# A change to a kernel

A Trainium2 kernel in raw Bass. Each change is traced through the code before it is run; then its result is given, and at the end why.

## The inputs

From the reference program:

~~~python
kernel_name = 'mk_xattn_ffn_d2_seqx_r4_6aefb0'
~~~

The reference program's inputs, by name, type and shape:

~~~text
x: float32 [8, 112, 256]
ctx_1024: float32 [8, 375, 256]
mask_SxS2_fk0: float32 [112, 375]
L0_xattn_w_q: float32 [256, 256]
L0_xattn_b_q: float32 [256]
L0_xattn_w_kv: float32 [256, 512]
L0_xattn_b_kv: float32 [512]
L0_xattn_w_out: float32 [256, 256]
L0_xattn_b_out: float32 [256]
L0_ffn_centroids: float32 [8, 256]
L0_ffn_Wp: float32 [256, 256]
L0_ffn_bp: float32 [256]
L0_ffn_W1: float32 [8, 256, 1024]
L0_ffn_b1: float32 [8, 1024]
L0_ffn_W2: float32 [8, 1024, 256]
L0_ffn_b2: float32 [8, 256]
L1_xattn_Wq: float32 [256, 256]
L1_xattn_Wkv: float32 [512, 256]
L1_xattn_Wout: float32 [256, 256]
L1_ffn_w1: float32 [1024, 256]
L1_ffn_conv_w: float32 [1024, 1, 3]
L1_ffn_conv_b: float32 [1024]
L1_ffn_w2: float32 [256, 1024]
~~~

## The kernel

This version passes the check below. Parts that the changes do not touch are left out, as marked.

~~~python
import concourse.bass as bass
from concourse import mybir
from contextlib import ExitStack
F32 = mybir.dt.float32
F32R = mybir.dt.float32r
BF16 = mybir.dt.bfloat16
I32 = mybir.dt.int32
U32 = mybir.dt.uint32
ALU = mybir.AluOpType
ACT = mybir.ActivationFunctionType
AX = mybir.AxisListType
B, S, D = 8, 112, 256
# ... lines 13 to 16 left out
T = B * S
DC = D // 128
HALF = T // 2
E, F = 8, 1024
# ... lines 21 to 24 left out
NT = (2 * T + E * 127) // 128
# ... lines 26 to 29 left out
            ins = nc.tensor.matmul(out, a, b, start=first and k == 0 and n == 0,
                                   stop=last and k == len(w) - 1 and n == 2)
    return ins
def xattn_ffn_kernel(nc, x, ctx, mask, w_q0, b_q0, w_kv0, b_kv0, w_out0, b_out0, centroids, w_p, b_p,
                     w_1, b_1, w_2, b_2, w_q1, w_kv1, w_out1, w_up, conv_w, conv_b, w_down, out):
    main = ExitStack()
    scope = [main]
    def sb(name, shape, dt=F32):
        return scope[-1].enter_context(nc.sbuf_tensor(name, shape, dt))
    def pb(name, shape=(128, 512), dt=F32):
        return scope[-1].enter_context(nc.psum_tensor(name, list(shape), dt))
    phase_sems = []
    def sem(name):
        phase_sems.append(nc.alloc_semaphore(name))
        return phase_sems[-1]
    def end_phase():
        nc.clear_and_free_semaphores(list(phase_sems))
        phase_sems.clear()
# ... lines 48 to 54 stand in the diff
        ident = sb("ident", [128, 128])
        ones = sb("ones", [128, 128])
        xn = sb("xn", [S, B, D])
        w_ud = sb("w_ud", [128, 2 * D * FC])
# ... lines 59 to 65 stand in the diff
        cen = sb("cen", [E, D])
        b1_nat = sb("b1_nat", [E * FC, 128])
        w_raw = sb("w_raw", [128, 4, DC, D])
        mask_sb = sb("mask_sb", [S, SK])
        w2_all = sb("w2_all", [128, E, FC * D])
        b1_t = sb("b1_t", [128, E, FC])
        cen_s = sb("cen_s", [E, 4])
        cen_c = sb("cen_c", [E, D])
        cen_t = sb("cen_t", [128, DC, E])
        cen_t2 = sb("cen_t2", [128, DC, E])
        cn = sb("rt_cn", [S, E])
        ncn1 = sb("rt_ncn1", [S, E])
        y_junk = sb("rt_y_junk", [S, D])
        nsq = sb("rt_nsq", [S, B])
        floor = sb("rt_floor", [S, B])
        root = sb("rt_root", [S, B])
        at = 0
# ... lines 83 to 108 left out
                def link(ins):
                    n[0] += 1
                    ins.then_inc(s, 1)
                    eng.wait_ge(s, n[0])
# ... lines 113 to 117 left out
        def attention_layer(tag, scale, sources, transposed, x_from, bias_q, bias_kv, bias_out, mask):
            st = ExitStack()
            scope.append(st)
            with st:
                wr = sb(f"{tag}_wr", [128, 2, 4, DC, D], F32R)
                qz = sb(f"{tag}_qz", [128, 2, 2, DC, T], F32R)
# ... lines 124 to 160 left out
                else:
                    xnt, qp = xh
                    back = w2_flat[0:S, 0:2 * B * D].rearrange("p (j b d) -> p j b d", j=2, b=B)
# ... lines 164 to 181 left out
                back_in = [] if first else [sem(f"{tag}_back_in{i}") for i in range(B)]
# ... lines 183 to 201 left out
                e_out = sem(f"{tag}_e_out")
# ... lines 203 to 301 left out
                with nc.Block() as block:
                    @block.sync
                    def _(sp):
# ... lines 305 to 330 left out
                        if first:
                            load_ctx(1)
                            load_ctx(2)
                            sp.dma_start(wp_x[:, :, 0:D], w_p.rearrange("(c p) n -> p c n", p=128)).then_inc(small_in, 16)
                            sp.dma_start(bp_x[:, 0:D], b_p.rearrange("(o n) -> o n", o=1).broadcast_to([S, D]))\
                                .then_inc(small_in, 16)
                            sp.dma_start(cen[:], centroids).then_inc(small_in, 16)
                            sp.dma_start(b1_nat[:], b_1.rearrange("e (c p) -> (e c) p", p=128)).then_inc(small_in, 16)
                            for b in range(B):
                                if b == 2:
                                    for e in range(2):
                                        load_w2(sp, e, w2_first)
                                keep_context(b)
                                if b + 3 < B:
                                    load_ctx(b + 3)
                            for lo, hi in ((0, 4), (4, 7), (7, B)):
                                sp.wait_ge(y_normal, hi)
                                sp.dma_start(xn_rows.rearrange("(b s) d -> s b d", s=S)[:, lo:hi], xn[:, lo:hi]).then_inc(xn_kept, 16)
                            sp.wait_ge(w2_first, 32)
# ... lines 350 to 355 stand in the diff
                            sp.wait_ge(conv_in, 32)
                    @block.gpsimd
                    def _(pool):
                        g_ = nc.gpsimd
                        def context(b, c):
                            wait_read(pool, "ct", b, c)
                            wait_filled(pool, "k", b - 1, 1)
                            wait_filled(pool, "v", b - 1, 1)
                            pool.wait_ge(ct_kept, 16 * b)
                            g_.tensor_copy(ct_all[:, 0, 0, c, 0:SK], ct_raw[:, c]).then_inc(ct_hi, 1)
                            pool.wait_ge(ct_hi, 2 * (b - 1) + c + 1)
                            g_.tensor_tensor(ct_all[:, 0, 1, c, 0:SK], ct_raw[:, c], ct_all[:, 0, 0, c, 0:SK].bitcast(F32),
                                             ALU.subtract).then_inc(ct_lo, 1)
                        def keys(b, m):
                            wait_read(pool, "k", b, m)
                            if b >= 2:
                                pool.wait_ge(s_filled, 4 * (b - 1))
                            g_.tensor_copy(kp[:, b % 2, 0, m], k_raw[:, m]).then_inc(k_hi, 1)
                            pool.wait_ge(k_hi, 2 * (b - ahead) + m + 1)
                            g_.tensor_tensor(kp[:, b % 2, 1, m], k_raw[:, m], kp[:, b % 2, 0, m].bitcast(F32),
                                             ALU.subtract).then_inc(k_lo, 1)
                        def output(b):
# ... lines 378 to 380 left out
                            g_.tensor_copy(ot[:, 0], ot_raw[:]).then_inc(o_hi, 1)
                            pool.wait_ge(o_hi, b + 1)
                            g_.tensor_tensor(ot[:, 1], ot_raw[:], ot[:, 0].bitcast(F32), ALU.subtract).then_inc(o_lo, 1)
                        def biased(b):
                            wait_read(pool, "bo")
                            pool.wait_ge(xn_out, parts[part_of(b) + 1])
                            g_.tensor_tensor(x_sb[:, b], x_sb[:, b], bo_all[:], ALU.add).then_inc(x_biased, 1)
                        def deviation(n):
                            bs = slice(parts[n], parts[n + 1])
                            pool.wait_ge(mv_out, parts[n + 1])
                            g_.tensor_scalar(var[:, bs], mv[:, bs, 1], LN_EPS, None, ALU.add).then_inc(var_out, 1)
                            pool.wait_ge(var_out, n + 1)
                            g_.tensor_tensor(rstd[:, bs], var[:, bs], power[:, bs], ALU.pow).then_inc(rstd_out, 1)
                        def next_deviation(b):
                            pool.wait_ge(y_mv, b + 1)
                            g_.tensor_scalar(var[:, b:b + 1], mv[:, b, 1:2], LN_EPS, None, ALU.add).then_inc(y_var, 1)
                            pool.wait_ge(y_var, b + 1)
                            g_.tensor_tensor(rstd[:, b:b + 1], var[:, b:b + 1], power[:, 0:1], ALU.pow).then_inc(y_rstd, 1)
                        def next_normal(b):
                            pool.wait_ge(y_rstd, b + 1)
                            g_.tensor_scalar(xn[:, b], x_sb[:, b], mv[:, b, 0:1], rstd[:, b:b + 1], ALU.subtract,
                                             ALU.mult).then_inc(y_normal, 1)
                        def next_quantized(b):
                            pool.wait_ge(h_scale, 2 * b + 2)
                            g_.tensor_scalar(xr[:, b], xn[:, b], rs[:, 0, b:b + 1], NR, ALU.mult, ALU.add).then_inc(h_round, 1)
                            pool.wait_ge(h_round, b + 1)
                            g_.tensor_scalar(xr[:, b], xr[:, b], NR, dq[:, 0, b:b + 1], ALU.subtract, ALU.mult).then_inc(h_quant, 1)
                        def norms(part, lo, hi):
                            pool.wait_ge(y_sq, hi)
                            g_.tensor_scalar(floor[:, lo:hi], nsq[:, lo:hi], 1e-14, None, ALU.max).then_inc(y_floor, 1)
                            pool.wait_ge(y_floor, part + 1)
                            g_.tensor_tensor(root[:, lo:hi], floor[:, lo:hi], power[:, lo:hi], ALU.pow).then_inc(y_root, 1)
                        def load_turned(b):
                            if b >= 2:
                                wait_filled(pool, "k", b - 2, 1)
# ... lines 416 to 431 stand in the diff
                        if first:
                            g_.memset(ct_all[:, 0, :, :, SK:SKP].bitcast(F32), 0.0).then_inc(filled, 1)
                            g_.memset(vx[:, :, :, :, DH:32], 1.0).then_inc(filled, 1)
# ... lines 435 to 444 stand in the diff
                                deviation(steps[t + 2])
                            if g == 0 and 0 < b and b + 2 < B and not first:
                                load_turned(b + 2)
                            if g == 1:
                                if ahead <= b + 1 < B:
                                    keys(b + 1, 0)
                                if b >= 1 and mask is None:
                                    biased(b - 1)
                            if g == 2:
                                if b >= 1:
                                    output(b - 1)
                                if ahead <= b + 1 < B:
                                    keys(b + 1, 1)
                            if g == 3 and b + 2 < B and first:
                                context(b + 2, 0)
                                context(b + 2, 1)
                            if g == 0 and b >= 2:
# ... lines 462 to 466 left out
                            if first and t == 13:
                                pool.wait_ge(cen_ss, 1)
                                g_.tensor_scalar(cen_s[:, 1:2], cen_s[:, 0:1], 1e-14, None, ALU.max).then_inc(cen_pow, 1)
                                pool.wait_ge(cen_pow, 1)
                                g_.tensor_tensor(cen_s[:, 3:4], cen_s[:, 1:2], power[0:E, 0:1], ALU.pow).then_inc(cen_pow, 1)
                                pool.wait_ge(cen_pow, 2)
                                g_.tensor_scalar(cen_s[:, 2:3], cen_s[:, 3:4], 0.95, 1.0, ALU.mult, ALU.min).then_inc(cen_pow, 1)
                            if first and t == 17:
                                pool.wait_ge(cen_turned, 1)
                                g_.tensor_tensor(cen_t2[:], cen_t[:], cen_t[:], ALU.mult).then_inc(cen_sq, 1)
# ... lines 477 to 482 left out
                    def _(act):
# ... lines 484 to 548 left out
                        def exps(t, i):
# ... lines 550 to 556 left out
                            last.then_inc(e_out, 1)
# ... lines 558 to 705 left out
                            for b in range(5, B):
                                next_turned(b)
                                squares(b - 3)
                            for b in range(B - 3, B):
                                squares(b)
                    @block.vector
                    def _(dve):
                        v = nc.vector
                        def moments(n):
                            bs = range(parts[n], parts[n + 1])
                            if x_from is not None:
                                dve.wait_ge(x_in[n], 16)
                            for b in bs:
                                if not first:
                                    dve.wait_ge(added, 2 * b + 2)
                                v.bn_stats(stats[:, b], x_sb[:, b]).then_inc(stats_out, 1)
                            for b in bs:
# ... lines 723 to 729 stand in the diff
                                v.scalar_tensor_tensor(x_sb[:, b], back[:, j, b], share[:, j, b:b + 1], x_sb[:, b],
                                                       ALU.mult, ALU.add).then_inc(added, 1)
                        def normal(n):
                            dve.wait_ge(rstd_out, n + 1)
                            for b in range(parts[n], parts[n + 1]):
                                v.tensor_scalar(xn[:, b], x_sb[:, b], mv[:, b, 0:1], rstd[:, b:b + 1], ALU.subtract,
                                                ALU.mult).then_inc(xn_out, 1)
                        def weight(n, which):
                            dve.wait_ge(w_hi, 2 * n + 2)
                            src = bank("wt", which)[:, 0:DC * D] if transposed else w_raw[:, which].rearrange("p c d -> p (c d)")
                            hi = wr[:, 0, which].rearrange("p c d -> p (c d)")
                            lo = wr[:, 1, which].rearrange("p c d -> p (c d)")
                            if which < 2:
                                for e in range(2):
                                    ins = v.tensor_tensor(by_row_group(lo, e), head_sorted(src, e),
                                                          by_row_group(hi, e).bitcast(F32), ALU.subtract)
                            else:
# ... lines 747 to 949 left out
                    def _(pe):
# ... lines 951 to 1034 left out
                        def scores(t):
# ... lines 1036 to 1043 left out
                            if t:
                                pe.wait_ge(e_out if mask is None else max_out, 2 * t)
# ... lines 1046 to 1051 left out
                        def turned(t, kc):
                            if kc == 0:
                                pe.wait_ge(e_out, 2 * t + 2)
# ... lines 1055 to 1148 left out
                        def next_turned(b):
                            pe.wait_ge(y_normal, b + 1)
                            if b == 0:
                                pe.wait_ge(e_out, 2 * NQ)
# ... lines 1153 to 1266 left out
                        if first:
                            projected(3)
                            next_turned(5)
                            projected(4)
                            next_turned(6)
                            projected(5)
                            projected(6)
                            next_turned(7)
                            projected(7)
            end_phase()
        def experts_phase(next_weights):
            st = ExitStack()
            scope.append(st)
            with st:
                b1_e = sb("b1_e", [128, 2, FC])
                b2_all = sb("b2_all", [128, E, D])
                power = sb("ex_power", [S, 2 * B])
                tick = sb("ex_tick", [1, 1])
# ... lines 1285 to 1293 stand in the diff
                root2 = sb("rt_root2", [S, 2, B])
                chosen = sb("rt_chosen", [S, B + 1, E], BF16)
                earlier = sb("rt_earlier", [S, S], BF16)
                ones_b = sb("rt_ones_b", [S, S], BF16)
                lower = sb("rt_lower", [S, E, E])
                low_tiles = sb("rt_low_tiles", [S, E, E])
                n_tiles = sb("rt_n_tiles", [S, E])
                end_tile = sb("rt_end_tile", [S, E])
                first_tile = sb("rt_first_tile", [S, E])
                at_slot = sb("rt_at_slot", [S, B, E])
                at_pair = sb("rt_at_pair", [S, 2, B, E])
# ... lines 1305 to 1311 stand in the diff
                past = sb("rt_past", [1, NT, E])
                expert_f = sb("rt_expert_f", [1, NT])
                expert = sb("rt_expert", [1, NT], I32)
                w1_s = sb("w1_s", [128, 3, DC, F])
                xg = sb("ex_xg", [128, 3, D])
                xg_t = sb("ex_xg_t", [128, 2, D])
                h_t = sb("ex_h_t", [128, 2, FC, 128])
                y_sb = sb("ex_y_sb", [128, 2, D])
                wsum = sb("wsum", [128, 2])
                wrec = sb("wrec", [128, 2])
                scratch = sb("ex_scratch", [S, 2, B, D])
                at_place = scratch[:, 0, 0:4].rearrange("p b d -> p (b d)").bitcast(BF16).rearrange("p (n i) -> p n i", i=128)
                n_of = 2 * B * (NT + 1)
                tail = scratch[:, 1, 4:B].rearrange("p b d -> p (b d)")
                tile_of = tail[:, 0:n_of].rearrange("p (n i) -> p n i", n=2 * B)
                in_tile = scratch[:, 0, 4:6].rearrange("p b d -> p (b d)")[:, 0:n_of].rearrange("p (n i) -> p n i", n=2 * B)
                row_of = tail[:, n_of:2 * n_of].rearrange("p (n i) -> p n i", n=2 * B)
                hb = [pb(f"ex_h{i}", (128, 1024)) for i in range(2)]
                yb = [pb(f"ex_y{i}") for i in range(2)]
                tb = [pb(f"ex_t{i}") for i in range(2)]
                w2_in = sem("ex_w2_in")
                b2_in = sem("ex_b2_in")
                flat_out = sem("ex_flat_out")
                counted = sem("ex_counted")
                consts_out = sem("ex_consts_out")
                pair_ready = sem("rt_pair_ready")
                root2_ready = sem("rt_root2_ready")
                chosen_out = sem("rt_chosen_out")
                rank_ps = sem("rt_rank_ps")
# ... lines 1341 to 1347 stand in the diff
                xg_ps = sem("ex_xg_ps")
                xg_out = sem("ex_xg_out")
                b1_out = sem("ex_b1_out")
                h_ps = sem("ex_h_ps")
                h_out = sem("ex_h_out")
                e_ps = sem("ex_e_ps")
                e_out = sem("ex_e_out")
                e_stored = [sem(f"ex_e_stored{i}") for i in range(2)]
                ffn_in = sem("ex_ffn_in")
                next_in = sem("ex_next_in")
                ws_out = sem("ex_ws_out")
                ws_ps = sem("ex_ws_ps")
                wq_out = sem("ex_wq_out")
                link_dve = chain("ex_dve_chain")
                with nc.Block() as block:
                    @block.sync
                    def _(sp):
                        for e in range(2, E):
                            load_w2(sp, e, w2_in)
                        sp.dma_start(b2_all[:], b_2.rearrange("(o e) d -> o e d", o=1)
                                     .broadcast_to([128, E, D])).then_inc(b2_in, 16)
                        def load_w1(i):
                            at = sp.value_load(expert[0:1, i:i + 1], min_val=0, max_val=E - 1)
                            sp.dma_start(w1_s[:, i % 3], w_1[bass.ds(at, 1)].rearrange("o (c p) f -> p (o c) f", p=128))\
                                .then_inc(w1_in[i % 3], 16)
                        sp.wait_ge(expert_out, 1)
                        for i in range(NT):
                            if i == 1:
                                sp.dma_start(wu, w_up.rearrange("(c p) k -> p c k", p=128)).then_inc(ffn_in, 16)
                                sp.dma_start(wd, w_down.rearrange("(c p) k -> p c k", p=128)).then_inc(ffn_in, 16)
                            if i == 8:
                                for which in range(4):
                                    sp.dma_start(w_raw[:, which], next_weights[which]).then_inc(next_in, 16)
                                sp.dma_start(mask_sb[:], mask).then_inc(next_in, 16)
# ... lines 1382 to 1389 stand in the diff
                    @block.gpsimd
                    def _(pool):
                        g = nc.gpsimd
                        g.memset(power[:], 0.5).then_inc(flat_out, 1)
                        g.iota(whole["expert_no"][:], pattern=[[0, B], [1, E]], base=0, channel_multiplier=0).then_inc(counted, 1)
                        pool.wait_ge(counted, 1)
                        g.tensor_copy(real["expert_no"][:], whole["expert_no"][:]).then_inc(consts_out, 1)
                        g.memset(earlier[:], 1.0).then_inc(flat_out, 1)
                        g.memset(lower[:], 1.0).then_inc(flat_out, 1)
                        g.memset(ones_b[:], 1.0).then_inc(flat_out, 1)
                        g.memset(chosen[:, B], 0.0).then_inc(flat_out, 1)
                        g.iota(whole["tile_no"][:], pattern=[[1, NT], [0, E]], base=0, channel_multiplier=0).then_inc(counted, 1)
                        g.iota(whole["place_no"][:], pattern=[[1, 128]], base=0, channel_multiplier=0).then_inc(counted, 1)
                        g.iota(whole["row_no"][:], pattern=[[0, 1]], base=0, channel_multiplier=1).then_inc(counted, 1)
                        for j in range(2):
                            g.iota(row_of_i[:, j * B:(j + 1) * B], pattern=[[S, B], [0, NT + 1]], base=0, channel_multiplier=0)\
                                .then_inc(counted, 1)
                        g.iota(tile_of_i[:], pattern=[[0, 2 * B], [1, NT + 1]], base=0, channel_multiplier=0)\
                            .then_inc(counted, 1)
                        pool.wait_ge(flat_out, 5)
                        g.affine_select(out=earlier[:], in_=earlier[:], compare_op=ALU.is_gt, fill=0.0, base=0,
                                        pattern=[[1, S]], channel_multiplier=-1).then_inc(consts_out, 1)
                        g.affine_select(out=lower[:], in_=lower[:], compare_op=ALU.is_ge, fill=0.0, base=0,
                                        pattern=[[1, E], [-1, E]], channel_multiplier=0).then_inc(consts_out, 1)
                        pool.wait_ge(counted, 7)
                        g.tensor_copy(tile_of, tile_of_i[:]).then_inc(consts_out, 1)
                        g.tensor_copy(row_of, row_of_i[:]).then_inc(consts_out, 1)
                        for n in ("tile_no", "place_no", "row_no"):
# ... lines 1418 to 1423 stand in the diff
                            g.indirect_dma_start(out=xg[:, i % 3], out_offset=None, in_=xn_rows[:],
                                                 in_offset=bass.IndirectOffsetOnAxis(ap=source[:, i:i + 1], axis=0))\
                                .then_inc(xg_in[i % 3], 16)
                            if i == 2:
# ... lines 1428 to 1433 stand in the diff
                        a.activation(tick[:], ones[0:1, 0:1], ACT.Gelu)
                        act.wait_ge(expert_out, 1)
                        for i in range(3):
                            at = act.value_load(expert[0:1, i:i + 1], min_val=0, max_val=E - 1)
                            act.dma_start(w1_s[:, i], w_1[bass.ds(at, 1)].rearrange("o (c p) f -> p (o c) f", p=128))\
                                .then_inc(w1_in[i], 16)
                        for i in range(NT):
                            act.wait_ge(b1_out, i + 1)
                            if i >= 2:
                                act.wait_ge(e_ps, i - 1)
                            for f in range(FC):
                                if f % 4 == 0:
                                    act.wait_ge(h_ps, 2 * i + f // 4 + 1)
                                last = a.activation(h_t[:, i % 2, f], hb[i % 2][:, f * 128:(f + 1) * 128], ACT.Gelu,
                                                    bias=b1_e[:, i % 2, f:f + 1])
                                if f % 4 == 3:
                                    last.then_inc(h_out, 1)
                    @block.vector
                    def _(dve):
# ... lines 1453 to 1458 left out
                        a, den, eq, iota = r2["a"], r2["den"], r2["eq"], real["expert_no"]
# ... lines 1460 to 1473 left out
                        def nearest(m, onehot):
# ... lines 1475 to 1478 left out
                            link(v.tensor_tensor(onehot, iota[:], wide(r1["i1"][:]), ALU.is_equal))
# ... lines 1480 to 1485 left out
                        ranks = tb[1][0:S, 0:B * E].rearrange("p (b e) -> p b e", b=B)
                        total = tb[1][0:S, B * E:(B + 1) * E]
                        link(v.tensor_scalar(n_tiles[:], total, 1.0 / 128, 127.0 / 256, ALU.mult, ALU.add))
                        link(v.tensor_scalar(n_tiles[:], n_tiles[:], NR, NR, ALU.add, ALU.subtract))
                        link(v.tensor_tensor(low_tiles[:], n_tiles[:].rearrange("p (o e) -> p o e", o=1)
                                             .broadcast_to([S, E, E]), lower[:], ALU.mult))
                        link(v.tensor_reduce(end_tile[:], low_tiles[:], AX.X, ALU.add))
                        link(v.tensor_tensor(past[:], end_tile[0:1].rearrange("p (o e) -> p o e", o=1)
                                             .broadcast_to([1, NT, E]), real["tile_no"][:], ALU.is_le))
                        link(v.tensor_reduce(expert_f[:], past[:], AX.X, ALU.add))
                        v.tensor_scalar(expert[:], expert_f[:], float(E - 1), None, ALU.min).then_inc(expert_out, 1)
                        link(v.tensor_tensor(first_tile[:], end_tile[:], n_tiles[:], ALU.subtract))
                        link(v.scalar_tensor_tensor(at_slot[:], over(first_tile[:]), 128.0, ranks, ALU.mult, ALU.add))
                        link(v.tensor_tensor(at_pair[:], oh[:], at_slot[:].rearrange("p (o b) e -> p o b e", o=1)
                                             .broadcast_to([S, 2, B, E]), ALU.mult))
                        link(v.tensor_reduce(slot_f[:], at_pair[:], AX.X, ALU.add))
                        slots = slot_f[:].rearrange("p j b -> p (j b)")
                        link(v.tensor_scalar(tile_f[:], slots, 1.0 / 128, -127.0 / 256, ALU.mult, ALU.add))
                        link(v.tensor_scalar(tile_f[:], tile_f[:], NR, NR, ALU.add, ALU.subtract))
# ... lines 1505 to 1521 stand in the diff
                            at = experts[i]
                            if i >= 2:
                                dve.wait_ge(h_out, 2 * i - 2)
                            v.tensor_copy(b1_e[:, i % 2:i % 2 + 1], b1_t[:, bass.ds(at, 1)]).then_inc(b1_out, 1)
                        def turned(i):
                            dve.wait_ge(xg_ps, i + 1)
                            if i >= 2:
                                dve.wait_ge(h_ps, 2 * i - 2)
                            v.tensor_copy(xg_t[:, i % 2], tb[i % 2][:, 0:D]).then_inc(xg_out, 1)
                        def result(i):
                            dve.wait_ge(e_ps, i + 1)
                            if i == 0:
                                dve.wait_ge(b2_in, 16)
                            if i >= 2:
                                dve.wait_ge(e_stored[i % 2], 16 * (i // 2))
                            if i == 8:
                                dve.wait_ge(ws_ps, 1)
                                link(v.tensor_scalar(wmean[:], yb[0][:, D:D + 2], 1.0 / (D * F), 1e-5, ALU.mult, ALU.max))
                            v.tensor_tensor(y_sb[:, i % 2:i % 2 + 1], yb[i % 2][:, 0:D].rearrange("p (o d) -> p o d", o=1),
                                            b2_all[:, bass.ds(experts[i], 1)], ALU.add).then_inc(e_out, 1)
                        def shares():
                            dve.wait_ge(root2_ready, 1)
                            link(v.tensor_tensor(pair2[:], pair2[:], root2[:], ALU.add))
                            link(v.tensor_tensor(r1["z"][:], pair2[:, 0], pair2[:, 1], ALU.add))
                            link(v.reciprocal(r1["m1"][:], r1["z"][:]))
                            v.tensor_tensor(share[:, 0], pair2[:, 1], r1["m1"][:], ALU.mult)
                            v.tensor_tensor(share[:, 1], pair2[:, 0], r1["m1"][:], ALU.mult)
                        def ternary(n, step):
                            flat = (wu, wd)[n].rearrange("p a b -> p (a b)")
                            if step == 0:
                                if n == 0:
                                    link(v.reciprocal(wrec[:], wmean[:]))
                                v.tensor_scalar(flat, flat, wrec[:, n:n + 1], NR, ALU.mult, ALU.add).then_inc(wq_out, 1)
                            else:
                                dve.wait_ge(wq_out, 3 * n + step)
                                if step == 1:
                                    v.tensor_scalar(flat, flat, NR, -1.0, ALU.subtract, ALU.max).then_inc(wq_out, 1)
                                else:
                                    v.tensor_scalar(flat, flat, 1.0, None, ALU.min).then_inc(wq_out, 1)
# ... lines 1561 to 1566 stand in the diff
                            if i + 2 < NT:
                                turned(i + 2)
                            result(i)
                            if i + 2 < NT:
                                staged(i + 2)
                            if 4 <= i < 6:
                                dve.wait_ge(ffn_in, 32)
                                v.tensor_reduce(wsum[:, i - 4:i - 3], (wu, wd)[i - 4][:].rearrange("p a b -> p (a b)"), AX.X,
                                                ALU.add, apply_absolute_value=True).then_inc(ws_out, 1)
                            if i == 6:
                                shares()
                            if 9 <= i < 15:
                                ternary((i - 9) // 3, (i - 9) % 3)
                    @block.tensor
                    def _(pe):
                        pe.wait_ge(chosen_out, 1)
                        pe.wait_ge(consts_out, 2)
                        pe.wait_ge(flat_out, 5)
                        nc.tensor.matmul(tb[1][0:S, 0:(B + 1) * E], earlier[:], chosen[:].rearrange("p b e -> p (b e)"),
                                         start=True, stop=False)
                        for n in range(1, B + 1):
                            last = nc.tensor.matmul(tb[1][0:S, n * E:(B + 1) * E], ones_b[:],
                                                    chosen[:, 0:B + 1 - n].rearrange("p b e -> p (b e)"), start=False, stop=n == B)
                        last.then_inc(rank_ps, 1)
                        for n in range(2 * B):
                            pe.wait_ge(place_out, n + 3)
                            for part in range(2):
# ... lines 1594 to 1599 stand in the diff
                                pe.wait_ge(xg_out, i - 1)
                            for c in range(DC):
                                last = nc.tensor.transpose(tb[i % 2][:, c * 128:(c + 1) * 128],
                                                           xg[:, i % 3, c * 128:(c + 1) * 128], ident[:])
                            last.then_inc(xg_ps, 1)
                        def up(i):
                            pe.wait_ge(xg_out, i + 1)
                            pe.wait_ge(w1_in[i % 3], 16 * (i // 3 + 1))
                            if i >= 2:
                                pe.wait_ge(h_out, 2 * i - 2)
                            for f in range(FC):
                                for k in range(DC):
                                    last = nc.tensor.matmul(hb[i % 2][:, f * 128:(f + 1) * 128],
                                                            w1_s[:, i % 3, k, f * 128:(f + 1) * 128],
                                                            xg_t[:, i % 2, k * 128:(k + 1) * 128], start=k == 0, stop=k == 1)
                                if f % 4 == 3:
                                    last.then_inc(h_ps, 1)
                        experts = []
                        def down(i):
                            experts.append(pe.value_load(expert[0:1, i:i + 1], min_val=0, max_val=E - 1))
                            pe.wait_ge(h_out, 2 * i + 2)
                            if i == 0:
                                pe.wait_ge(w2_in, 16 * (E - 2))
                            if i >= 2:
                                pe.wait_ge(e_out, i - 1)
                            if i == 8:
                                pe.wait_ge(ws_out, 2)
                                nc.tensor.matmul(yb[0][:, D:D + 2], ones[:], wsum[:], start=True, stop=True).then_inc(ws_ps, 1)
                            for f in range(FC):
# ... lines 1629 to 1635 stand in the diff
                        for i in range(NT):
                            if i + 2 < NT:
                                turn(i + 2)
                            if i + 1 < NT:
                                up(i + 1)
                            down(i)
            end_phase()
        def bit_ffn_phase():
            st = ExitStack()
            scope.append(st)
            with st:
                HB = B // 2
                stats = sb("bf_stats", [S, 6])
                mv = sb("bf_mv", [S, 2])
                var = sb("bf_var", [S, 1])
                rstd = sb("bf_rstd", [S, 1])
                power = sb("bf_power", [S, 1])
                conv = sb("bf_conv", [128, 2, HB, S])
                hs = sb("bf_hs", [128, FC, T])
                hr = sb("bf_hr", [128, 2, HALF], I32)
                hq = sb("bf_hq", [128, FC, T], BF16)
# ... lines 1657 to 1948 left out
def kernel(**inputs):
# ... lines 1950 to 1955 left out
    for name in _INS:
        a = _np.ascontiguousarray(inputs[name])
        arrays[f"in_{name}"] = a
        args.append(nc.dram_tensor(f"in_{name}", a.shape, _mybir.dt.from_np(a.dtype), kind="ExternalInput").ap())
    args.append(nc.dram_tensor("out_x", (B, S, D), _mybir.dt.float32, kind="ExternalOutput").ap())
# ... lines 1961 to 1963 left out
~~~

## The check

Each version is built for the chip and then run in the instruction-level simulator with its race detector on. The run must end, and the outputs must be finite and agree with the reference within bounds. A version can fail by a data race, a semaphore race, a deadlock, NaN or inf, wrong values, a read of memory that it has not written, or a refusal by the build. The simulator fills memory that was never written with NaN and refuses most reads of bytes that still belong to an earlier tile.

## Change 1, to the kernel above

~~~diff
--- before.py
+++ after.py
@@ -48,7 +48,7 @@
         nc.all_engine_barrier()
         scope.pop()
     xn_rows = nc.dram_tensor("xn_rows", (T, D), F32)
-    y_slots = nc.dram_tensor("y_slots", (NT * 128, D), F32)
+    y_rows = nc.dram_tensor("y_rows", (3 * T, D), F32)
     ct_dram = nc.dram_tensor("ct_dram", (B, 128, 2 * DC * SKP), F32)
     with main:
         x_sb = sb("x_sb", [S, B, D])
@@ -59,7 +59,6 @@
         wu = w_ud[:, 0:FC * D].rearrange("p (c k) -> p c k", c=FC)
         wd = w_ud[:, FC * D:2 * FC * D].rearrange("p (c k) -> p c k", c=DC)
         wmean = sb("wmean", [128, 2])
-        slot = sb("slot", [S, 2, B], U32)
         share = sb("share", [S, 2, B])
         wp_x = sb("wp_x", [128, DC, D + E])
         bp_x = sb("bp_x", [S, D + E])
@@ -350,6 +349,9 @@
                             sp.wait_ge(ct_kept, 16 * B)
                             sp.wait_ge(small_in, 64)
                         else:
+                            for b in range(B):
+                                sp.dma_start(back[:, :, b], y_rows[T:3 * T].rearrange("(j b s) d -> s j b d", j=2, b=B)[:, :, b])\
+                                    .then_inc(back_in[b], 16)
                             sp.dma_start(cw[:], conv_w.rearrange("(c p) o k -> p c (o k)", p=128)).then_inc(conv_in, 16)
                             sp.dma_start(cb[:], conv_b.rearrange("(c p) -> p c", p=128),
                                          allow_slow_non_contiguous=True).then_inc(conv_in, 16)
@@ -416,16 +418,8 @@
                                 wait_filled(pool, "v", b - 2, 1)
                             g_.dma_start(ct_all[:, b % 2].rearrange("p i c n -> p (i c n)"), ct_dram[b].bitcast(F32R))\
                                 .then_inc(ctx_in[b % 2], 16)
-                        def gather(b):
-                            for j in range(2):
-                                g_.indirect_dma_start(
-                                    out=back[:, j, b], out_offset=None, in_=y_slots[:],
-                                    in_offset=bass.IndirectOffsetOnAxis(ap=slot[:, j, b:b + 1], axis=0))\
-                                    .then_inc(back_in[b], 16)
                         if not first:
                             load_turned(0)
-                            for b in range(2):
-                                gather(b)
                             load_turned(1)
                             g_.memset(xnt[:, :, :, 2 * S:256].bitcast(F32), 0.0).then_inc(padded, 1)
                         g_.memset(power[:], -0.5).then_inc(filled, 1)
@@ -435,10 +429,7 @@
                         pool.wait_ge(filled, 1)
                         deviation(0)
                         if not first:
-                            for b in range(2, B):
-                                gather(b)
-                                if b == 3:
-                                    load_turned(2)
+                            load_turned(2)
                         for t in range(-1, NQ + 4):
                             b, g = divmod(t, 4)
                             if t + 2 in steps:
@@ -723,7 +714,7 @@
                                 dve.wait_ge(stats_out, b + 1)
                                 v.bn_aggr(mv[:, b], stats[:, b]).then_inc(mv_out, 1)
                         def combined(b):
-                            dve.wait_ge(back_in[b], 32)
+                            dve.wait_ge(back_in[b], 16)
                             for j in range(2):
                                 if j:
                                     dve.wait_ge(added, 2 * b + 1)
@@ -1285,9 +1276,9 @@
                 r1 = {n: sb(f"rt_{n}", [S, B]) for n in ("sc", "xs", "m1", "i1", "z")}
                 r2 = {n: sb(f"rt_{n}", [S, B, E]) for n in ("a", "den", "eq")}
                 whole = {n: sb(f"rt_{n}_i", shape, I32) for n, shape in
-                         (("expert_no", [S, B, E]), ("tile_no", [1, NT, E]), ("place_no", [S, 128]), ("row_no", [S, 1]))}
+                         (("expert_no", [S, B, E]), ("tile_no", [1, NT, E]), ("place_no", [S, 128]), ("row_no", [128, 1]))}
                 real = {n: sb(f"rt_{n}", shape) for n, shape in
-                        (("expert_no", [S, B, E]), ("tile_no", [1, NT, E]), ("place_no", [S, 128]), ("row_no", [S, 1]))}
+                        (("expert_no", [S, B, E]), ("tile_no", [1, NT, E]), ("place_no", [S, 128]), ("row_no", [128, 1]))}
                 oh = sb("rt_oh", [S, 2, B, E])
                 pair2 = sb("rt_pair", [S, 2, B])
                 prod2 = sb("rt_prod", [S, 2, B])
@@ -1305,7 +1296,10 @@
                 slot_f = sb("rt_slot_f", [S, 2, B])
                 tile_f = sb("rt_tile_f", [S, 2 * B])
                 place_f = sb("rt_place_f", [S, 2 * B])
-                token_in = sb("rt_token_in", [S, 2 * B, 2, NT + 1], BF16)
+                token_in = sb("rt_token_in", [S, 2 * B, 3, NT + 1], BF16)
+                target = sb("rt_target", [128, NT], U32)
+                empty = sb("rt_empty", [128, NT])
+                chosen_row = sb("rt_chosen_row", [128, NT])
                 source = sb("rt_source", [128, NT], U32)
                 tile_of_i = sb("rt_tile_of_i", [S, 2 * B, NT + 1], I32)
                 row_of_i = sb("rt_row_of_i", [S, 2 * B, NT + 1], I32)
@@ -1341,7 +1335,9 @@
                 place_out = sem("rt_place_out")
                 source_ps = sem("rt_source_ps")
                 source_out = sem("rt_source_out")
-                slot_out = sem("rt_slot_out")
+                choice_in = sem("rt_choice_in")
+                choice_ps = sem("rt_choice_ps")
+                target_out = sem("rt_target_out")
                 expert_out = sem("rt_expert_out")
                 w1_in = [sem(f"ex_w1_in{i}") for i in range(3)]
                 xg_in = [sem(f"ex_xg_in{i}") for i in range(3)]
@@ -1382,8 +1378,6 @@
                             if i + 3 < NT:
                                 sp.wait_ge(h_ps, 2 * i + 2)
                                 load_w1(i + 3)
-                            sp.wait_ge(e_out, i + 1)
-                            sp.dma_start(y_slots[i * 128:(i + 1) * 128], y_sb[:, i % 2]).then_inc(e_stored[i % 2], 16)
                         sp.wait_ge(next_in, 80)
                         sp.wait_ge(e_stored[0], 16 * ((NT + 1) // 2))
                         sp.wait_ge(e_stored[1], 16 * (NT // 2))
@@ -1418,6 +1412,12 @@
                             g.tensor_copy(real[n][:], whole[n][:]).then_inc(consts_out, 1)
                         pool.wait_ge(xn_kept, 48)
                         pool.wait_ge(source_out, 1)
+                        def scatter(i):
+                            pool.wait_ge(e_out, i + 1)
+                            if i == 0:
+                                pool.wait_ge(target_out, 1)
+                            g.indirect_dma_start(out=y_rows[:], out_offset=bass.IndirectOffsetOnAxis(ap=target[:, i:i + 1], axis=0),
+                                                 in_=y_sb[:, i % 2], in_offset=None).then_inc(e_stored[i % 2], 16)
                         for i in range(NT):
                             if i >= 3:
                                 pool.wait_ge(xg_ps, i - 2)
@@ -1428,6 +1428,10 @@
                                 pool.wait_ge(pair_ready, 1)
                                 g.tensor_tensor(root2[:].rearrange("p j b -> p (j b)"), prod2[:].rearrange("p j b -> p (j b)"),
                                                 power[:], ALU.pow).then_inc(root2_ready, 1)
+                            if i >= 5:
+                                scatter(i - 5)
+                        for i in range(NT - 5, NT):
+                            scatter(i)
                     @block.scalar
                     def _(act):
                         a = nc.scalar
@@ -1505,17 +1509,25 @@
                         link(v.scalar_tensor_tensor(place_f[:], tile_f[:], -128.0, slots, ALU.mult, ALU.add))
                         link(v.tensor_tensor(in_tile, tile_of, tile_f[:].rearrange("p (n o) -> p n o", o=1)
                                              .broadcast_to([S, 2 * B, NT + 1]), ALU.is_equal))
-                        v.tensor_scalar(token_in[:, :, 0], in_tile, real["row_no"][:], None, ALU.mult).then_inc(place_out, 1)
+                        v.tensor_scalar(token_in[:, :, 0], in_tile, real["row_no"][0:S], None, ALU.mult).then_inc(place_out, 1)
                         v.tensor_tensor(token_in[:, :, 1], in_tile, row_of, ALU.mult).then_inc(place_out, 1)
                         for n in range(2 * B):
                             v.tensor_scalar(at_place[:, n], real["place_no"][:], place_f[:, n:n + 1], None, ALU.is_equal)\
                                 .then_inc(place_out, 1)
-                        v.tensor_copy(slot[:], slot_f[:]).then_inc(slot_out, 1)
+                        for j in range(2):
+                            v.tensor_scalar(token_in[:, j * B:(j + 1) * B, 2], in_tile[:, j * B:(j + 1) * B], 1.0 + j, None, ALU.mult)\
+                                .then_inc(choice_in, 1)
                         link(v.tensor_scalar(prod2[:], pair2[:], 1.0, None, ALU.add))
                         link(v.tensor_scalar(root2[:], pair2[:], -1.0, None, ALU.add))
                         v.tensor_tensor(prod2[:], prod2[:], root2[:], ALU.mult).then_inc(pair_ready, 1)
                         dve.wait_ge(source_ps, 1)
                         v.tensor_copy(source[:], tb[0][:, 0:NT]).then_inc(source_out, 1)
+                        def targets():
+                            dve.wait_ge(choice_ps, 1)
+                            link(v.tensor_copy(chosen_row[:], tb[0][:, 0:NT]))
+                            link(v.scalar_tensor_tensor(chosen_row[:], yb[1][:, 0:NT], float(T), chosen_row[:], ALU.mult, ALU.add))
+                            link(v.tensor_scalar(empty[:], yb[1][:, 0:NT], 0.0, real["row_no"][:], ALU.is_equal, ALU.mult))
+                            v.tensor_tensor(target[:], chosen_row[:], empty[:], ALU.add).then_inc(target_out, 1)
                         experts = []
                         def staged(i):
                             experts.append(dve.value_load(expert[0:1, i:i + 1], min_val=0, max_val=E - 1))
@@ -1561,6 +1573,7 @@
                         dve.wait_ge(expert_out, 1)
                         for i in range(2):
                             staged(i)
+                        targets()
                         for i in range(2):
                             turned(i)
                         for i in range(NT):
@@ -1594,6 +1607,11 @@
                                 last = nc.tensor.matmul(tb[0][:, 0:NT + 1], at_place[:, n], token_in[:, n, part],
                                                         start=n + part == 0, stop=n + part == 2 * B)
                         last.then_inc(source_ps, 1)
+                        pe.wait_ge(choice_in, 2)
+                        for n in range(2 * B):
+                            last = nc.tensor.matmul(yb[1][:, 0:NT + 1], at_place[:, n], token_in[:, n, 2],
+                                                    start=n == 0, stop=n == 2 * B - 1)
+                        last.then_inc(choice_ps, 1)
                         def turn(i):
                             pe.wait_ge(xg_in[i % 3], 16 * (i // 3 + 1))
                             if i >= 2:
@@ -1629,7 +1647,7 @@
                                 last = nc.tensor.matmul(yb[i % 2][:, 0:D].rearrange("p (o d) -> p o d", o=1), h_t[:, i % 2, f], w2_all[:, bass.ds(experts[i], 1), f * D:(f + 1) * D],
                                                         start=f == 0, stop=f == FC - 1)
                             last.then_inc(e_ps, 1)
-                        pe.wait_ge(source_out, 1)
+                        pe.wait_ge(target_out, 1)
                         turn(0)
                         turn(1)
                         up(0)
~~~

### Trace

1. Hunks in order.
 - DRAM `y_slots` (NT*128 rows) becomes `y_rows` (3T rows), and `slot` goes.
 - The second attention layer's SP issues 8 plain loads into `back`, one increment of 16 each on `back_in[b]`. The Pool gathers go, `load_turned(2)` stays, and `combined` waits for 16.
 - `row_no` grows to 128 partitions and `token_in` to 3 parts. `target`, `empty`, `chosen_row` are new, and so are `choice_in`, `choice_ps`, `target_out`. `slot_out` goes.
 - SP loses its `e_out` wait and store. Pool gains `scatter(i)`, lagging 5 trips.
 - DVE writes part 2 of `token_in` and runs `targets()`. PE adds 16 matmuls into `yb[1]` and waits for `target_out`.

2. Sizes. T = 896, and NT = (1792 + 1016)//128 = 21. `y_rows` has 2688 rows. A real slot has choice 1 or 2 and token 0..895, so its target runs from 896 to 2687, in bounds. An empty slot has choice 0 and token 0, so its target is `row_no`, 0..127. Each (token, choice) pair has one slot, so rows T..3T are all written once. The load reads `y_rows[T:3*T]` as (j b s), which matches T*(1+j) + 112b + s. No read meets an unwritten row.

3. Are the numbers exact? Part 0 holds at most 111 and part 1 multiples of 112 up to 784 (49*16), both exact in bf16. Part 2 holds 0, 1 or 2. The one-hot `at_place` selects one term, so the sums are exact. `scalar_tensor_tensor` adds 896*choice to the token, and `empty` is (choice == 0)*row_no. The index values are right.

4. Are the operands legal? `scalar_tensor_tensor` takes `yb[1]` from PSUM and `chosen_row` from SBUF, one PSUM tensor input, as the Trainium skill on PSUM asks. `empty` takes immediate 0.0 and a [128,1] fp32 scalar, for which `row_no` now has all 128 partitions. `token_in` uses `[0:S]` of it. The scatter's source is [128, D] in SBUF and its index [128,1] U32. The SP load pairs [112, 2, 256] with [112, 2, 256], partition first.

5. New PSUM writes. `yb[1]` has 512 fp32 columns and the group fills 22, with `start` at n = 0 and stop at n = 15. PE waits for `choice_in` 2, raised after both j writes. All `at_place` writes were covered by `place_out` 18 at n = 15. `in_tile` at scratch blocks 4:6 (352 of 512 values) is apart from `at_place` in 0:4. Could DVE read `tb[0]` or `yb[1]` while PE writes them? `turn(0)` and every later write stand behind `pe.wait_ge(target_out, 1)`, and the three dependent DVE reads are chained by `link`. During the choice matmuls DVE may read `tb[0]`, another bank. This closes.

6. Start-up cycle? DVE raises `choice_in` before `dve.wait_ge(source_ps, 1)`. PE finishes source, then choice. DVE copies source, runs `staged(0)`, `staged(1)`, then `targets()`, then `turned(0)`. PE's `turn(0)` needs `target_out` and `xg_in`, and Pool gathers once `source_out` is 1. No cycle.

7. Does the 5-trip lag block? Take `result(8)`: it waits for `e_stored[0] >= 64`, scatters 0, 2, 4, 6. Scatter 6 is in Pool trip 11, which needs `xg_ps >= 9`, that is `turn(8)`, well before `down(8)`, and `e_out >= 7`. First trip: `result(2)` needs scatter 0 in trip 5, with `xg_ps >= 3`, `turn(2)`. Last: `result(20)` needs scatter 18, in the tail, with `e_out >= 19`. The loop gives scatters 0..15 and the tail 16..20. Evens are 11, odds 10, and SP's final waits are 176 and 160. No hang.

8. `y_sb` reuse. `result(i)` rewrites slot i%2 after scatter i-2 has given its full 16, and scatter i follows `e_out` i+1. Two scatters on one semaphore are never in flight together, since scatter i is issued only after `result(i)` saw scatter i-2 complete. The semaphores close.

9. SP lost the `e_out` wait. `load_w1(i+3)` still waits for `h_ps` 2i+2, so `up(i)` has read slot i%3. The loads of `wu` at i = 1 and `w_raw` at i = 8 can come earlier. The printed users of `wu` wait for `ffn_in` 32. Any left-out user of `w_raw` in this phase cannot be checked.

10. Second layer. SP's final waits on both `e_stored` semaphores and the phase end order scatters before the `back` loads. `back_in[b]` gets exactly 16 and `combined` waits for 16. SP lines before the branch are left out. `load_turned(2)` keeps its place before the loop.

11. Now scatter against scatter in DRAM. Does any wait order scatter i after scatter i-1? Scatter i waits for `e_out >= i+1`. `result(i)` waited only for `e_stored[i % 2]`, scatter i-2. The semaphore of scatter i-1 is first waited for by `result(i+1)`. So scatters i-1 and i may be in flight together. Both sit on the Pool queue, but the Trainium skill on DMA says two DMAs through one queue are not ordered in their writes.

12. Do they touch the same rows? 2688 places hold 1792 pairs, so 896 are empty. An empty place p of any tile goes to row p. If counts lie near 224 per expert, about 16 tiles are used and tiles 16..20 are wholly empty: scatters 19 and 20 both write rows 0..127. Adjacent partly filled tiles can share rows as well. Since at most 21 tiles exist with this many empties, an overlap between neighbours is very likely. If indirect targets are taken as all of `y_rows`, scatters 0 and 1 already clash.

13. Does it harm values? Rows 0..127 are never read, so results stay right. The fault is only the unordered write pair. Within one DMA the empty rows are distinct by partition, which meets the unique-index rule.

14. Weighing. Indexing, banks, semaphores and progress all close. What remains is the dump-row write-after-write between consecutive scatters, with no ordering wait. Whether the detector treats two indirect writes of one Pool queue as unordered is not shown, so a pass stays quite possible. The forecast is a data race on `y_rows`. In case of a pass, the riskiest access is the `y_sb` read, closed by `dve.wait_ge(e_stored[i % 2], 16 * (i // 2))`.

Verdict before the run: it fails with a data race (chance of passing: 46 in 100).

### Result

The version failed with a data race.

~~~text
RaceCondition: Single-core race (core 0)
WRITE(y_rows) without proper synchronization with prior op WRITE(y_rows) that updates ex_e_stored1 to 96, but this WRITE only waited on ex_e_stored1 >= 80 since its last clear or decrement (54 increments before that are not counted). Both are SDMA packets (numbered per (queue, engine) ring, over the whole run, in the order their producers registered them): prior is packet #28 on SWDGE queue 0 (qPoolDynamic) engine 8; current is packet #30 on SWDGE queue 0 (qPoolDynamic) engine 8: same ring (engine 8), but no packet from #28 up to (not including) #30 carries DMB or WB, and a bit on the later pa [cut]
Prior Instruction I-4506 :  PL DMACopy out=[dt.float32@y_rows_set:[[256, 2688], [1, 256]]] in=[dt.float32@ex_y_sb_set+256:[[512, 128], [1, 256]], dt.uint32@rt_target_set+11:[[21, 128], [1, 1]], R[Pool_last_index_4504]] queue=qPoolDynamic mode=Copy oob_is_err=True cce_op=AluOpType.bypass single_packet=False ant_dge_precooked=False  update:S[ex_e_stored1]+=16
Current Instruction I-4514 :  PL DMACopy out=[dt.float32@y_rows_set:[[256, 2688], [1, 256]]] in=[dt.float32@ex_y_sb_set:[[512, 128], [1, 256]], dt.uint32@rt_target_set+12:[[21, 128], [1, 1]], R[Pool_last_index_4512]] queue=qPoolDynamic mode=Copy oob_is_err=True cce_op=AluOpType.bypass single_packet=False ant_dge_precooked=False  update:S[ex_e_stored0]+=16
~~~

## Trying a fix

Step 11 found this fault. The message's target column 11 is scatter 11, which raises `ex_e_stored1` to 96; column 12 is scatter 12, covered only to 80 by `result(11)`. The message is cut. Scatter i needs scatter i-1's full count, best waited for on Pool.

~~~diff
--- before.py
+++ after.py
@@ -1417,4 +1417,6 @@
                             if i == 0:
                                 pool.wait_ge(target_out, 1)
+                            else:
+                                pool.wait_ge(e_stored[(i - 1) % 2], 16 * ((i - 1) // 2 + 1))
                             g.indirect_dma_start(out=y_rows[:], out_offset=bass.IndirectOffsetOnAxis(ap=target[:, i:i + 1], axis=0),
                                                  in_=y_sb[:, i % 2], in_offset=None).then_inc(e_stored[i % 2], 16)
~~~

Scatter i-1 is number (i-1)//2 + 1 on its semaphore, so scatter 12 now waits for 96 and all scatters form one chain. Pool issued the awaited DMA earlier, so no cycle arises, and the next increment follows the wait. The remaining risk is a fault hidden behind this one: the earlier `w_raw` load or the second layer's plain loads of `back`, whose left-out neighbours cannot be checked. A pass is likely. Chance of passing: 84 in 100.

The patched version passed the check.

The pass confirms that with each scatter held for the full count of the one before, the check finds no race or stall; the patched version was not run on a chip. The wait cures the fault. It gives up the overlap of neighbouring scatters, and holds Pool's next gather back too. Instead, `result(i)` could wait for scatter i-1, or `y_rows` could have separate dump rows for each tile; neither was run. The forecast's worry over `w_raw` and `back` guessed at left-out lines.

## Why change 1 failed

The deciding rule is in the Trainium skill on DMA: two DMAs on one queue are not ordered in their writes; the full completion count, waited for before the second is issued, orders them. Before the change no such wait was needed, since each tile's store went to its own 128 rows of `y_slots`.

On a chip the result would likely be unharmed (not run). The 1792 real targets are distinct rows in 896..2687, the clash is confined to rows 0..127, which the load `y_rows[T:3 * T]` never reads, and each row write is 1024 B, above the 512 B below which the skill page says SDMA does read-modify-write.

The trace in hindsight. The forecast was right. Step 11 decided it, and steps 12 and 13 found the shared rows and that they are unread.

Steps 2, 7 and 12 hold in their counts: 21 tiles, 2688 - 1792 = 896 empty places, final waits 176 and 160.

Step 12 rested on a guess about counts near 224 per expert, and its remark on scatters 0 and 1 was conditional. Why the reported pair came first is not shown. Steps 9 and 10 left `w_raw` users and unseen SP lines open; the patched version's pass shows no fault there under the check. Step 14's doubt, whether the detector takes two writes of one Pool queue as unordered, is settled: it does.

When stores to separate rows become indirect scatters that send unused entries to shared dump rows, check that each scatter is ordered behind every earlier scatter that may write the same rows, for example by a wait, direct or through another engine, for that scatter's full completion count before the next is issued, or by an explicit Pool drain behind those scatters; alternating semaphores that guard only the source buffer leave neighbouring scatters unordered.
